# A change to a kernel

A Trainium2 kernel in Tile for eight cores. Each change is traced through the code before it is run; then its result is given, and at the end why.

## The inputs

From the reference program:

~~~python
kernel_name = 'mk_prb_d2_jaxref_r8_9c1601'
~~~

The reference program's inputs, by name, type and shape, before any split over the cores:

~~~text
L0_attn_hidden_states: bfloat16 [2, 1024, 256]
L0_attn_q_w: bfloat16 [256, 256]
L0_attn_q_b: bfloat16 [256]
L0_attn_k_w: bfloat16 [256, 256]
L0_attn_k_b: bfloat16 [256]
L0_attn_v_w: bfloat16 [256, 256]
L0_attn_v_b: bfloat16 [256]
L0_attn_o_w: bfloat16 [256, 256]
L0_attn_o_b: bfloat16 [256]
L0_ffn_W_up: bfloat16 [1024, 256]
L0_ffn_W_gate: bfloat16 [1024, 256]
L0_ffn_W_down: bfloat16 [256, 1024]
L1_attn_q_w: bfloat16 [256, 256]
L1_attn_k_w: bfloat16 [256, 256]
L1_attn_v_w: bfloat16 [256, 256]
L1_attn_q_b: bfloat16 [256]
L1_attn_k_b: bfloat16 [256]
L1_attn_v_b: bfloat16 [256]
L1_attn_out_w: bfloat16 [256, 256]
L1_attn_out_b: bfloat16 [256]
L1_ffn_SU_ug: bfloat16 [256]
L1_ffn_SU_dp: bfloat16 [1024]
L1_ffn_Wscale_ug: bfloat16 [2048]
L1_ffn_Wscale_dp: bfloat16 [256]
L1_ffn_W_up: bfloat16 [1024, 256]
L1_ffn_W_gate: bfloat16 [1024, 256]
L1_ffn_W_down: bfloat16 [256, 1024]
~~~

## The kernel

This version passes the check below.

~~~python
import ml_dtypes
import numpy as np
from concourse import mybir
import concourse.bass as bass
AF = mybir.ActivationFunctionType
OP = mybir.AluOpType
AX = mybir.AxisListType
BF = mybir.dt.bfloat16
F32 = mybir.dt.float32
ALL = ("core_a", "core_b", "hbm")
GROUPS = [list(range(8))]
def input_shard_spec():
    spec = {"L0_attn_hidden_states": ("core_a", ("core_b", "hbm"), None)}
    for n in ("L0_attn_q_w", "L0_attn_k_w", "L0_attn_v_w", "L0_attn_o_w",
              "L1_attn_q_w", "L1_attn_k_w", "L1_attn_v_w", "L1_attn_out_w",
              "L0_ffn_W_up", "L0_ffn_W_gate",
              "L1_ffn_W_up", "L1_ffn_W_gate", "L1_ffn_W_down"):
        spec[n] = (ALL, None)
    spec["L0_ffn_W_down"] = (None, ALL)
    spec["L1_ffn_Wscale_dp"] = (ALL,)
    return spec
def _hadamard(n):
    h = np.ones((1, 1), np.float32)
    while h.shape[0] < n:
        h = np.block([[h, h], [h, -h]])
    return h.astype(np.float32)
def kernel(tc, ins, outs):
    nc = tc.nc
    V, S, G, PE, SP = nc.vector, nc.scalar, nc.gpsimd, nc.tensor, nc.sync
    out = outs[0]
    of = out[:, :, :].flatten_outer_dims()
    p = np.arange(128)
    h128 = _hadamard(128)
    eye = np.eye(128, dtype=np.float32)
    blk = (p[:, None] // 16 == p[None, :] // 16).astype(np.float32)
    cst_a = nc.inline_tensor(np.concatenate([eye, -eye], 1).astype(ml_dtypes.bfloat16), name="cst_a")
    rep = ((p[:, None] % 32 == 16) & (p[:, None] // 32 == p[None, :] // 32)).astype(np.float32)
    cst_b = nc.inline_tensor(np.concatenate([blk, h128, -h128, rep], 1).astype(ml_dtypes.bfloat16), name="cst_b")
    inv = 1.0 / 10000.0 ** (np.arange(0, 16, 2, dtype=np.float32) / 16)
    ang = np.arange(1024, dtype=np.float32)[None, :] * inv[p % 8][:, None].astype(np.float32)
    sgn = np.where(p % 16 < 8, -1.0, 1.0)[:, None]
    rope = np.zeros((128, 4, 2, 256), np.float32)
    rope[:, :, 0, :] = np.cos(ang).reshape(128, 4, 256)
    rope[:, :, 1, :] = (np.sin(ang) * sgn).reshape(128, 4, 256)
    rope_d = nc.inline_tensor(rope.transpose(1, 0, 2, 3).copy(), name="rope_tab")
    ET = mybir.EngineType
    with tc.sbuf_pool(name="sb", bufs=1) as sb, \
            tc.manual_schedule(engines={ET.PE, ET.Activation, ET.DVE, ET.Pool, ET.SP}):
        def T(shape, dt, name):
            return sb.tile(shape, dt, name=name)
        def mm(o, l, r, first, last=False):
            PE.matmul(o, lhsT=l, rhs=r, start=first, stop=last, skip_group_check=True)
        def fl(ap):
            return ap.rearrange("p a b -> p (a b)")
        LQ, LK, SHIFT = 745.0, 330.0, 45.0
        gshape = {"efl": [128, 8, 6], "ekr": [128, 8, 512], "easum": [128, 8, 3], "e0": [128, 8, 8, 32], "e2u": [128, 8, 256], "e2g": [128, 8, 256],
                  "ekv": [128, 8, 34], "e2b": [128, 8, 256], "e1": [128, 12, 8, 32], "e3a": [128, 8, 512], "ek0": [128, 8, 256],
                  "ev": [128, 8, 512], "ek1": [128, 8, 256], "e3b": [128, 8, 256], "fin0": [128, 8, 256],
                  "fin1": [128, 8, 256], "fin2": [128, 8, 256]}
        gat = {n: T(sh, F32 if n in ("easum", "ekv", "efl") else BF, n) for n, sh in gshape.items()}
        cctx = tc.collective(replica_groups=GROUPS, shared_outs=[t[:] for t in gat.values()], sems=len(gat))
        cc = cctx.__enter__()
        gsem = dict(zip(gat, cc.sems))
        def bcast(n, src, pat="R p f -> S p R f", dst=None):
            dst = gat[n][:] if dst is None else dst
            cc.remote_dma_broadcast_einops(dst, src, remote_sem=gsem[n], repeat=pat)
            cc.wait_inc(gsem[n], 16, acquire=[dst])
        u0 = T([128, 3, 256], BF, "u0")
        SP.dma_start(out=u0[:, 0, :], in_=ins["L0_ffn_W_up"][:, :])
        SP.dma_start(out=u0[:, 1, :], in_=ins["L0_ffn_W_gate"][:, :])
        SP.dma_start(out=u0[:, 2, :].rearrange("p (t e) -> p t e", t=2),
                     in_=ins["L0_ffn_W_down"][:, :].rearrange("(t p) e -> p t e", p=128))
        ca = T([128, 256], BF, "ca")
        SP.dma_start(out=ca[:], in_=cst_a[:, :])
        wn0 = T([128, 256], BF, "wn0")
        x = T([128, 2, 256], BF, "x")
        SP.dma_start(out=x[:], in_=ins["L0_attn_hidden_states"][0, :, :].rearrange("(t p) d -> p t d", p=128))
        for i, n in enumerate(("q", "k", "v", "o")):
            (SP, SP, G, G)[i].dma_start(out=wn0[32 * i:32 * i + 32, :], in_=ins[f"L0_attn_{n}_w"][:, :])
        cbm = T([128, 512], BF, "cbm")
        ident, nident = ca[:, 0:128], ca[:, 128:256]
        mask, had, nhad = cbm[:, 0:128], cbm[:, 128:256], cbm[:, 256:384]
        rowb = T([128, 8, 256], BF, "rowb")
        V.memset(rowb[:], 0.0)
        rows = {}
        for i, n in enumerate(("L0_attn_k_b", "L0_attn_v_b", "L0_attn_q_b", "L0_attn_o_b", "L1_attn_k_b",
                               "L1_attn_v_b", "L1_attn_q_b", "L1_attn_out_b")):
            rows[n] = rowb[:, i, :]
        def row_dma(n):
            SP.dma_start(out=rows[n][0:1, :], in_=ins[n][:].unsqueeze(0))
        for n in ("L0_attn_k_b", "L0_attn_v_b", "L0_attn_q_b"):
            row_dma(n)
        wn1 = T([128, 256], BF, "wn1")
        for i, n in enumerate(("q", "k", "v", "out")):
            SP.dma_start(out=wn1[32 * i:32 * i + 32, :], in_=ins[f"L1_attn_{n}_w"][:, :])
        u1 = T([128, 2, 256], BF, "u1")
        brA = T([12, 128], BF, "brA")
        SP.dma_start(out=cbm[:], in_=cst_b[:, :])
        SP.dma_start(out=brA[2:4, :], in_=ins["L1_ffn_SU_ug"][:].rearrange("(t p) -> t p", t=2))
        SP.dma_start(out=brA[4:12, :], in_=ins["L1_ffn_SU_dp"][:].rearrange("(t p) -> t p", t=8))
        SP.dma_start(out=u1[:, 0, :], in_=ins["L1_ffn_W_up"][:, :])
        SP.dma_start(out=u1[:, 1, :], in_=ins["L1_ffn_W_gate"][:, :])
        for n in ("L0_attn_o_b", "L1_attn_k_b", "L1_attn_q_b", "L1_attn_v_b"):
            row_dma(n)
        pid_sp = SP.partition_id()
        cs = T([128, 2, 256], F32, "cs")
        pos = SP.snap(pid_sp % 4)
        SP.dma_start(out=cs[:].unsqueeze(0).rearrange("a p b c -> p a b c"),
                     in_=rope_d[bass.ds(pos, 1), :, :, :].rearrange("a p b c -> p a b c"))
        d1 = T([32, 1024], BF, "d1")
        SP.dma_start(out=d1[:], in_=ins["L1_ffn_W_down"][:, :])
        dsc = T([32, 1], BF, "dsc")
        SP.dma_start(out=dsc[:], in_=ins["L1_ffn_Wscale_dp"][:].unsqueeze(1))
        row_dma("L1_attn_out_b")
        wrm = T([128, 512], BF, "wrm")
        V.memset(wrm[:], 0.0)
        ones = T([128, 256], BF, "ones")
        V.memset(ones[:], 0.0)
        V.memset(ones[0:1, :], 1.0)
        rsw = T([128, 2, 256], BF, "rsw")
        V.memset(rsw[:], 0.0)
        onesf = T([128, 128], F32, "onesf")
        V.memset(onesf[:], 1.0)
        pwr = T([128, 2], F32, "pwr")
        V.memset(pwr[:], -0.5)
        epsc = T([128, 1], F32, "epsc")
        V.memset(epsc[:], 1e-6)
        shift = T([128, 1], F32, "shift")
        V.memset(shift[:], -SHIFT)
        tiny = T([128, 256], BF, "tiny")
        G.memset(tiny[:], 1e-36)
        va = T([128, 2, 2, 130], BF, "va")
        V.memset(va[:, :, :, 128:130], 1.0)
        pid_v = V.partition_id()
        b4 = V.snap((pid_v // 4) * 4)
        b41 = V.snap((pid_v // 4) * 4 + 1)
        dum = T([128, 1], F32, "dum")
        S.activation(dum[:], epsc[:], AF.Exp)
        psa = tc.psum_pool(name="psa", bufs=1)
        pa = psa.__enter__()
        nps = [0]
        def PS(bank, shape, dt, name):
            nps[0] += 1
            return pa.tile(shape, dt, name=name, tag=f"p{nps[0]}", bufs=1, offset=2048 * bank)
        def warm(n, cols=512, bank=7):
            w = PS(bank, [128, 512], F32, "w")
            for _ in range(n):
                mm(w[:, 0:cols], wrm[:, 0:128], wrm[:, 0:cols], True, True)
        asum = T([128, 3], F32, "asum")
        ajunk = T([128, 3, 256], BF, "ajunk")
        for i in range(3):
            S.activation(ajunk[:, i, :], u0[:, i, :], AF.Abs, accum_out=asum[:, i:i + 1])
        easum = gat["easum"]
        bcast("easum", asum[:])
        ln = {}
        def ln_stat(src, tag, t):
            if t == 0:
                ln[tag] = (T([128, 2, 2], F32, f"mv{tag}"), T([128, 2], F32, f"ve{tag}"), T([128, 2], F32, f"rs{tag}"))
            mv, ve, rs = ln[tag]
            st = T([128, 6], F32, f"st{tag}{t}")
            V.bn_stats(out=st[:], in_=src[t])
            V.bn_aggr(out=mv[:, t, :], in_=st[:])
            V.tensor_scalar(ve[:, t:t + 1], mv[:, t, 1:2], 1e-5, None, OP.add)
            G.tensor_tensor(rs[:, t:t + 1], ve[:, t:t + 1], pwr[:, 0:1], OP.pow)
        def ln_apply(src, tag, mid=None):
            mv, _, rs = ln[tag]
            xn = T([128, 2, 256], BF, f"xn{tag}")
            xt = T([128, 2, 256], BF, f"xt{tag}")
            pt = [PS((3, 4)[kt], [128, 2, 128], BF, f"pt{tag}{kt}") for kt in range(2)]
            for t in range(2):
                V.tensor_scalar(xn[:, t, :], src[t], mv[:, t, 0:1], rs[:, t:t + 1], OP.subtract, OP.mult)
                for kt in range(2):
                    PE.transpose(pt[kt][:, t, :], xn[:, t, 128 * kt:128 * kt + 128], ident)
                if t == 0 and mid:
                    mid()
            S.copy(xt[:, 0, :], fl(pt[0][:]))
            V.tensor_copy(xt[:, 1, :], fl(pt[1][:]))
            return xt
        xs = [x[:, t, :] for t in range(2)]
        warm(6)
        pw0 = PS(0, [128, 2, 128], BF, "pw0")
        for kt in range(2):
            PE.transpose(pw0[:, kt, :], wn0[:, 128 * kt:128 * kt + 128], ident)
        wt0 = T([128, 256], BF, "wt0")
        S.copy(wt0[:], fl(pw0[:]))
        e0 = gat["e0"]
        bcast("e0", wt0[:].rearrange("p (a c) -> p a c", c=32), "R p a c -> S p a R c")
        e0v = e0[:].rearrange("p (k m) r c -> p k m (r c)", k=2)
        ln_stat(xs, "0", 0)
        ln_stat(xs, "0", 1)
        warm(1)
        pas = PS(1, [128, 24], F32, "pas")
        mm(pas[:], onesf[:], fl(easum[:]), True, True)
        warm(5)
        tsum = T([128, 3], F32, "tsum")
        V.tensor_reduce(tsum[:], pas[:].rearrange("p (r c) -> p c r", c=3), AX.X, OP.add)
        scl = T([128, 3], F32, "scl")
        V.tensor_scalar(scl[:], tsum[:], 1.0 / 262144.0, 1e-8, OP.mult, OP.add)
        thr = T([128, 2, 3], F32, "thr")
        V.tensor_scalar(thr[:, 0, :], scl[:], 0.5, None, OP.mult)
        V.tensor_scalar(thr[:, 1, :], scl[:], -0.5, None, OP.mult)
        hs0 = thr[:, 0, 0:1]
        tq = T([128, 3, 2, 256], BF, "tq")
        wt2 = T([128, 3, 256], BF, "wt2")
        qps = {}
        def quant_a(i, bank):
            V.tensor_scalar(tq[:, i, 0, :], u0[:, i, :], thr[:, 0, i:i + 1], None, OP.is_gt)
            V.tensor_scalar(tq[:, i, 1, :], u0[:, i, :], thr[:, 1, i:i + 1], None, OP.is_lt)
            pw2 = qps[i] = PS(bank, [128, 2, 128], F32, "pw2")
            for h in range(2):
                mm(pw2[:, h, :], tq[:, i, 0, 128 * h:128 * h + 128], ident, h == 0)
                mm(pw2[:, h, :], tq[:, i, 1, 128 * h:128 * h + 128], nident, False, True)
        def quant_b(i):
            S.copy(wt2[:, i, :], fl(qps[i][:]))
            if i < 2:
                bcast(("e2u", "e2g")[i], wt2[:, i, :])
        quant_a(0, 2)
        quant_b(0)
        xt0 = ln_apply(xs, "0")
        e2 = [gat["e2u"][:].rearrange("p r (k c) -> p r k c", k=2), gat["e2g"][:].rearrange("p r (k c) -> p r k c", k=2)]
        e2b = gat["e2b"]
        h0 = T([128, 8, 256], BF, "h0")
        th = T([128, 4, 512], BF, "th")
        ta = T([128, 4, 512], BF, "ta")
        gg = T([128, 4, 512], BF, "gg")
        def ffn0_mm(i, fp, bank):
            pf = PS(bank, [128, 2, 256], F32, "pf")
            for f in range(2):
                for kt in range(2):
                    mm(pf[:, f, :], e2[i][:, 2 * fp + f, kt, :], xt0[:, kt, :], kt == 0 and f == 0, kt == 1)
            return pf
        ups = {}
        def ffn0_up(fp, bank):
            pf = ffn0_mm(0, fp, bank)
            S.activation(th[:, fp, :], fl(pf[:]), AF.Tanh, scale=hs0)
            ups[fp] = pf
        def ffn0_ta(fp):
            V.scalar_tensor_tensor(ta[:, fp, :], th[:, fp, :], 1.0, fl(ups[fp][:]), OP.add, OP.mult)
        def ffn0_gate_a(fp, bank):
            pf = ffn0_mm(1, fp, bank)
            S.activation(gg[:, fp, :], fl(pf[:]), AF.Copy, scale=cprod[:])
        def ffn0_gate_b(fp):
            V.tensor_tensor(fl(h0[:, 2 * fp:2 * fp + 2, :]), ta[:, fp, :], gg[:, fp, :], OP.mult)
        pk = [PS((1, 7)[t], [128, 256], F32, f"pk{t}") for t in range(2)]
        pv0 = PS(3, [128, 2, 256], F32, "pv0")
        mk = T([128, 2, 256], F32, "mk")
        kp = T([128, 2, 256], BF, "kp")
        for t in range(2):
            mm(pk[t][:], ones[:, 0:128], rows["L0_attn_k_b"], True)
            for kt in range(2):
                mm(pk[t][:], xt0[:, kt, 128 * t:128 * t + 128], e0v[:, kt, 1, :], False, kt == 1)
            S.activation(mk[:, t, :], pk[t][:], AF.Relu, scale=-1.0)
        quant_a(1, 5)
        quant_b(1)
        quant_a(2, 6)
        for t in range(2):
            mm(pv0[:, t, :], ones[:, 0:128], rows["L0_attn_v_b"], t == 0)
            for kt in range(2):
                mm(pv0[:, t, :], xt0[:, kt, 128 * t:128 * t + 128], e0v[:, kt, 2, :], False, kt == 1)
        for t in range(2):
            S.activation(mk[:, t, :], mk[:, t, :], AF.Exp, scale=-1.0)
            V.scalar_tensor_tensor(kp[:, t, :], pk[t][:], 0.0, mk[:, t, :], OP.max, OP.add)
        S.copy(va[:, :, :, 0:128], pv0[:].rearrange("p t (m c) -> p t m c", m=2))
        quant_b(2)
        par = T([128, 2], F32, "par")
        pm = mask.rearrange("p (a b) -> p a b", b=32)
        for e in range(2):
            V.tensor_reduce(par[:, e:e + 1], pm[:, :, 16 * e:16 * e + 1].rearrange("p a b -> p (a b)"), AX.X, OP.max)
        pid_g = G.partition_id()
        wsc = ins["L1_ffn_Wscale_ug"][:].rearrange("(a r p) -> a r p", a=2, r=8)
        G.dma_start(out=brA[0:2, :].unsqueeze(1), in_=wsc[:, bass.ds(pid_g, 1), :])
        cprod = T([128, 1], F32, "cprod")
        ffn0_up(0, 2)
        ffn0_up(1, 0)
        G.tensor_scalar(cprod[:], scl[:, 0:1], scl[:, 1:2], scl[:, 2:3], OP.mult, OP.mult)
        G.tensor_scalar(cprod[:], cprod[:], 0.5, None, OP.mult)
        pw1 = PS(3, [128, 2, 128], BF, "pw1")
        for kt in range(2):
            PE.transpose(pw1[:, kt, :], wn1[:, 128 * kt:128 * kt + 128], ident)
        wt1 = T([128, 2, 192], BF, "wt1")
        S.copy(wt1[:, :, 0:128], pw1[:])
        wsrc = pw1[:, :, 0:64].rearrange("p k (g a d) -> p k g a d", a=2, d=8)
        wsv = wt1[:, :, 128:192].rearrange("p k (g a d) -> p k g a d", a=2, d=8)
        for a in range(2):
            S.copy(wsv[:, :, :, a, :], wsrc[:, :, :, 1 - a, :])
        pc = PS(1, [128, 2, 130], F32, "pc")
        for t in range(2):
            for m in range(2):
                mm(pc[:, m, :], kp[:, t, 128 * m:128 * m + 128], va[:, t, m, :], m == 0 and t == 0, t == 1)
        kvm = T([128, 2, 128], F32, "kvm")
        V.tensor_tensor(kvm[:], pc[:, :, 0:128], mask.unsqueeze(1).to_broadcast([128, 2, 128]), OP.mult)
        kvs = T([128, 2, 17], F32, "kvs")
        V.tensor_copy(kvs[:, :, 16:17], pc[:, :, 128:129])
        V.tensor_reduce(kvs[:, :, 0:16], kvm[:].rearrange("p m (h e) -> p m e h", h=8), AX.X, OP.add)
        ekv = gat["ekv"]
        bcast("ekv", fl(kvs[:]))
        bcast("e2b", wt2[:, 2, :])
        e1 = gat["e1"]
        e1v = e1[:].rearrange("p (k m) r c -> p k m (r c)", k=2)
        bcast("e1", wt1[:].rearrange("p a (m c) -> p (a m) c", c=32), "R p a c -> S p a R c")
        ffn0_ta(0)
        warm(1, 512, 6)
        ffn0_ta(1)
        pq = PS(4, [128, 2, 256], F32, "pq")
        for m in range(2):
            mm(pq[:, m, :], rows["L0_attn_q_b"][:, 128 * m:128 * m + 128], ones[:, :], m == 0)
            for kt in range(2):
                mm(pq[:, m, :], e0v[:, kt, 0, 128 * m:128 * m + 128], xt0[:, kt, :], False, kt == 1)
        mq = T([128, 2, 256], F32, "mq")
        rq = T([128, 2, 256], F32, "rq")
        qp = T([128, 2, 256], BF, "qp")
        S.activation(mq[:], pq[:], AF.Relu, scale=-1.0)
        warm(1, 256, 6)
        ffn0_up(2, 5)
        S.activation(mq[:], mq[:], AF.Exp, scale=-1.0)
        S.activation(rq[:], pq[:], AF.Relu)
        G.tensor_tensor(fl(qp[:]), fl(rq[:]), fl(mq[:]), OP.add)
        warm(1, 512, 6)
        ffn0_ta(2)
        ffn0_up(3, 3)
        warm(1, 512, 6)
        pcb = PS(7, [128, 12], BF, "pcb")
        PE.transpose(pcb[:], brA[:], ident[0:12, 0:12])
        cb = T([128, 12], F32, "cb")
        S.copy(cb[:], pcb[:])
        su_ug, su_dp = cb[:, 2:4], cb[:, 4:12]
        du = T([128, 2, 128], BF, "du")
        for i in range(2):
            G.tensor_scalar(du[:, i, :], ident, cb[:, i:i + 1], (1.0 / 32.0, 1.0 / 16.0)[i], OP.mult, OP.mult)
        dscf = T([32, 1], F32, "dscf")
        G.tensor_scalar(dscf[:], dsc[:], 1.0 / 32.0, None, OP.mult)
        dd = T([32, 32], BF, "dd")
        G.tensor_scalar(dd[:], ident[0:32, 0:32], dscf[:], None, OP.mult)
        for i, n in enumerate(("L1_attn_k_b", "L1_attn_q_b")):
            for a in range(2):
                G.tensor_copy(rsw[0:1, i, :].rearrange("p (g a d) -> p g a d", a=2, d=8)[:, :, a, :],
                              rows[n][0:1, :].rearrange("p (g a d) -> p g a d", a=2, d=8)[:, :, 1 - a, :])
        ffn0_gate_a(0, 2)
        ffn0_gate_a(1, 0)
        ffn0_gate_a(2, 5)
        y0 = [PS((6, 7)[t], [128, 256], F32, f"y0{t}") for t in range(2)]
        for t in range(2):
            mm(y0[t][:], ones[:, 0:128], rows["L0_attn_o_b"], True)
            mm(y0[t][:], ident, x[:, t, :], False)
        def ffn0_down(fs, ts=(0, 1)):
            for f in fs:
                for t in ts:
                    mm(y0[t][:], h0[:, f, 128 * t:128 * t + 128], e2b[:, f, :], False, f == 7)
        kvt = T([128, 34], F32, "kvt")
        V.tensor_reduce(kvt[:], ekv[:, bass.ds(b4, 4), :].rearrange("p r f -> p f r"), AX.X, OP.add)
        kbd = T([128, 2, 8, 17], BF, "kbd")
        V.tensor_tensor(kbd[:], mask.rearrange("p (h e) -> p h e", h=8)[:, :, 0].unsqueeze(1).unsqueeze(3).to_broadcast([128, 2, 8, 17]),
                        kvt[:].rearrange("p (m f) -> p m f", m=2).unsqueeze(2).to_broadcast([128, 2, 8, 17]), OP.mult)
        ffn0_ta(3)
        ffn0_gate_b(0)
        an = T([128, 2, 256], BF, "an")
        rz0 = T([128, 2, 16], F32, "rz0")
        pn = []
        for t in range(2):
            pn.append(PS((1, 4)[t], [128, 16, 17], F32, f"pn{t}"))
            for m in range(2):
                mm(pn[t][:, 8 * m:8 * m + 8, :], qp[:, m, 128 * t:128 * t + 128], kbd[:, m, :, :], m == 0, True)
        ffn0_gate_a(3, 3)
        for t in range(2):
            V.tensor_scalar(rz0[:, t, :], pn[t][:, :, 16], 1e-6, None, OP.add)
        ffn0_gate_b(1)
        for t in range(2):
            V.reciprocal(rz0[:, t, :], rz0[:, t, :])
        for t in range(2):
            V.tensor_tensor(an[:, t, :].rearrange("p (h e) -> p h e", h=16), pn[t][:, :, 0:16],
                            rz0[:, t, :].unsqueeze(2).to_broadcast([128, 16, 16]), OP.mult)
        ffn0_down(range(2))
        pu1 = PS(0, [128, 4, 128], F32, "pu1")
        for i in range(2):
            for kt in range(2):
                mm(pu1[:, 2 * i + kt, :], u1[:, i, 128 * kt:128 * kt + 128], du[:, i, :], i == 0 and kt == 0, True)
        ut = T([128, 4, 128], BF, "ut")
        S.copy(ut[:], pu1[:])
        utv = ut[:].rearrange("p (i k) c -> p i k c", i=2)
        ffn0_down(range(2, 4))
        pat = PS(1, [128, 2, 256], BF, "pat")
        for t in range(2):
            for m in range(2):
                PE.transpose(pat[:, m, 128 * t:128 * t + 128], an[:, t, 128 * m:128 * m + 128], ident)
        ffn0_gate_b(2)
        ffn0_gate_b(3)
        at0 = T([128, 2, 256], BF, "at0")
        V.tensor_copy(at0[:], pat[:])
        ffn0_down(range(4, 6))
        for t in range(2):
            ffn0_down(range(6, 8), (t,))
            for m in range(2):
                mm(y0[t][:], at0[:, m, 128 * t:128 * t + 128], e0v[:, m, 3, :], False, m == 1)
        pd1 = PS(5, [128, 8, 32], F32, "pd1")
        for t in range(8):
            mm(pd1[:, t, :], d1[:, 128 * t:128 * t + 128], dd[:], t == 0, True)
        dt_ = T([128, 256], BF, "dt_")
        S.copy(dt_[:], fl(pd1[:]))
        ph1 = PS(2, [128, 2, 2, 128], F32, "ph1")
        for k2 in range(2):
            for kt in range(2):
                mm(ph1[:, :, k2, :], nhad if (k2 == 1 and kt == 1) else had, utv[:, :, kt, :], k2 == 0 and kt == 0, kt == 1)
        wt3 = T([128, 2, 2, 128], BF, "wt3")
        for k2 in range(2):
            S.activation(wt3[:, :, k2, :], ph1[:, :, k2, :], AF.Copy, scale=su_ug[:, k2:k2 + 1])
        e3a = gat["e3a"]
        e3av = e3a[:].rearrange("p r (i k c) -> p r i k c", i=2, k=2)
        ys = [y0[t][:] for t in range(2)]
        ln_stat(ys, "1", 0)
        ln_stat(ys, "1", 1)
        bcast("e3a", wt3[:].rearrange("p a b c -> p (a b c)"))
        vb = T([128, 8, 16, 32], BF, "vb")
        G.memset(vb[:, :, :, 16:32], 0.0)
        G.memset(vb[:, :, :, 16:17], 1.0)
        warm(2, 512, 0)
        wa = T([128, 256], F32, "wa")
        def down_first():
            warm(1, 512, 0)
            ph2 = PS(0, [128, 256], F32, "ph2")
            mm(ph2[:], had, dt_[:], True, True)
            S.copy(wa[:], ph2[:])
            proj_b(pq0, 0, "L1_attn_q_b", 0)
        x1 = T([128, 2, 256], F32, "x1")
        def half(pp, j):
            return pp[j][:] if isinstance(pp, list) else pp[:, j, :]
        def proj_b(pp, mi, n, m):
            bs = (rows[n], rsw[:, 1 - mi, :])
            for j in range(2):
                mm(half(pp, j), bs[j][:, 128 * m:128 * m + 128], ones[:, :], j == 0 or isinstance(pp, list))
        def proj(pp, mi, m):
            for j, mm_ in enumerate((mi, mi + 4)):
                for kt in range(2):
                    mm(half(pp, j), e1v[:, kt, mm_, 128 * m:128 * m + 128], xt1[:, kt, :], False, kt == 1)
        pk0 = [PS((5, 1)[j], [128, 256], F32, f"pk0{j}") for j in range(2)]
        pq0 = PS(2, [128, 2, 256], F32, "pq0")
        proj_b(pk0, 1, "L1_attn_k_b", 0)
        xt1 = ln_apply(ys, "1", down_first)
        kT = T([128, 2, 256], BF, "kT")
        qT = T([128, 2, 256], BF, "qT")
        ek = [gat["ek0"], gat["ek1"]]
        ev = gat["ev"]
        def rope_a(pp):
            ra = sb.tile([128, 2, 256], F32, name="ra", tag="ra", bufs=2)
            V.tensor_tensor(ra[:], pp[:], cs[:], OP.mult)
            return ra
        def ropes(dst, pp, m):
            ra = sb.tile([128, 2, 256], F32, name="ra", tag="ra", bufs=2)
            if isinstance(pp, list):
                for j in range(2):
                    V.tensor_tensor(ra[:, j, :], pp[j][:], cs[:, j, :], OP.mult)
            else:
                V.tensor_tensor(ra[:], pp[:], cs[:], OP.mult)
            V.tensor_tensor(dst[:, m, :], ra[:, 0, :], ra[:, 1, :], OP.add)
        sq = T([128, 2, 2, 256], BF, "sq")
        kg = T([128, 2, 256], BF, "kg")
        def norms(m, i, bank):
            n2 = PS(bank, [128, 256], F32, "n2")
            mm(n2[:], mask, sq[:, m, i, :], True, True)
            return n2
        def kgate(m, bank):
            n2 = norms(m, 0, bank)
            V.scalar_tensor_tensor(kg[:, m, :], n2[:], LK, kT[:, m, :], OP.is_le, OP.mult)
            return n2
        qm = T([128, 2, 2, 2, 128], BF, "qm")
        plim = T([128, 2], F32, "plim")
        for e in range(2):
            G.tensor_scalar(plim[:, e:e + 1], par[:, e:e + 1], LQ + 1.0, -1.0, OP.mult, OP.add)
        def qsquare(m):
            V.tensor_tensor(sq[:, m, 1, :], qT[:, m, :], qT[:, m, :], OP.mult)
        def qmask(m, n2):
            for e in range(2):
                V.scalar_tensor_tensor(qm[:, m, :, e, :], n2[:].rearrange("p (t c) -> p t c", t=2), plim[:, e:e + 1],
                                       qT[:, m, :].rearrange("p (t c) -> p t c", t=2), OP.is_le, OP.mult)
        for t in range(2):
            mm(y0[t][:], ones[:, 0:128], rows["L1_attn_out_b"], False)
        proj(pk0, 1, 0)
        ropes(kT, pk0, 0)
        S.activation(sq[:, 0, 0, :], pk0[0][:], AF.Square)
        proj(pq0, 0, 0)
        S.activation(sq[:, 0, 1, :], pq0[:, 0, :], AF.Square)
        kgate(0, 3)
        bcast("ek0", kg[:, 0, :])
        pv = PS(1, [128, 2, 256], F32, "pv")
        for t in range(2):
            mm(pv[:, t, :], ones[:, 0:128], rows["L1_attn_v_b"], t == 0)
            for kt in range(2):
                mm(pv[:, t, :], xt1[:, kt, 128 * t:128 * t + 128], e1v[:, kt, 2, :], False, kt == 1)
        vn = T([128, 2, 256], BF, "vn")
        n2q = norms(0, 1, 4)
        S.copy(vn[:], pv[:])
        for t in range(2):
            S.copy(x1[:, t, :], y0[t][:])
        bcast("ev", fl(vn[:]))
        wt4 = T([128, 8, 32], BF, "wt4")
        def down_second():
            wb = T([128, 256], F32, "wb")
            src, dst = wa, wb
            for g in (1, 2, 4):
                sv = src[:].rearrange("p (a b c) -> p a b c", b=2, c=32 * g)
                dv = dst[:].rearrange("p (a b c) -> p a b c", b=2, c=32 * g)
                G.tensor_tensor(dv[:, :, 0, :], sv[:, :, 0, :], sv[:, :, 1, :], OP.add)
                G.tensor_tensor(dv[:, :, 1, :], sv[:, :, 0, :], sv[:, :, 1, :], OP.subtract)
                src, dst = dst, src
            G.tensor_tensor(wt4[:], src[:].rearrange("p (t c) -> p t c", t=8),
                            su_dp.unsqueeze(2).to_broadcast([128, 8, 32]), OP.mult)
        down_second()
        pk1 = PS(0, [128, 2, 256], F32, "pk1")
        proj_b(pk1, 1, "L1_attn_k_b", 1)
        proj(pk1, 1, 1)
        ropes(qT, pq0, 0)
        qmask(0, n2q)
        rk1 = rope_a(pk1)
        h1 = T([128, 8, 256], BF, "h1")
        th1 = T([128, 8, 256], BF, "th1")
        gt1 = T([128, 8, 256], BF, "gt1")
        pgs = {}
        def ffn1_gate(h, bank):
            pf = PS(bank, [128, 2, 256], F32, "pg")
            for f in range(2):
                for kt in range(2):
                    mm(pf[:, f, :], e3av[:, 2 * h + f, 1, kt, :], xt1[:, kt, :], kt == 0 and f == 0, kt == 1)
            S.activation(fl(th1[:, 2 * h:2 * h + 2, :]), fl(pf[:]), AF.Tanh, scale=0.5)
            pgs[h] = pf
        def ffn1_silu(h):
            V.scalar_tensor_tensor(fl(gt1[:, 2 * h:2 * h + 2, :]), fl(th1[:, 2 * h:2 * h + 2, :]), 1.0, fl(pgs[h][:]), OP.add, OP.mult)
        kb = [(T([128, 1, 2, 128], BF, f"kba{m}"), T([128, 3, 2, 128], BF, f"kbb{m}")) for m in range(2)]
        def kcopy(m):
            V.tensor_copy(kb[m][0][:].rearrange("p r t c -> p r (t c)"), ek[m][:, bass.ds(b4, 1), :])
            V.tensor_copy(kb[m][1][:].rearrange("p r t c -> p r (t c)"), ek[m][:, bass.ds(b41, 3), :])
        def vcopy():
            for t in range(2):
                V.tensor_copy(vb[:].rearrange("p (r t) h c -> p r t h c", t=2)[:, :, t, :, 0:16],
                              ev[:, bass.ds(b4, 4), 256 * t:256 * t + 256].rearrange("p r (h c) -> p r h c", h=16))
        for g in (1, 2, 3, 0):
            ffn1_gate(g, 4 + g)
        kcopy(0)
        for g in (1, 2, 3, 0):
            ffn1_silu(g)
        y1 = None
        pus = [None] * 4
        def ffn1_up(u):
            f, kt = u // 2, u % 2
            h = f // 2
            if u % 4 == 0:
                pus[h] = PS((7, 6)[h % 2], [128, 2, 256], F32, "pu")
            mm(pus[h][:, f % 2, :], e3av[:, f, 0, kt, :], xt1[:, kt, :], u % 4 == 0, kt == 1)
            if u % 4 == 3:
                V.tensor_tensor(h1[:, 2 * h:2 * h + 2, :], gt1[:, 2 * h:2 * h + 2, :], pus[h][:], OP.mult)
        e3b = gat["e3b"]
        e3bv = e3b[:].rearrange("p r (t c) -> p r t c", t=8)
        def ffn1_down(i):
            nonlocal y1
            if i == 0:
                y1 = PS(6, [128, 2, 256], F32, "y1")
            t, f = i // 8, i % 8
            mm(y1[:, t, :], h1[:, f, 128 * t:128 * t + 128], e3bv[:, :, f, :], i == 0)
        pq1 = [None]
        def q1(j):
            if j == 0:
                pq1[0] = PS(5, [128, 2, 256], F32, "pq1")
            bs = (rows["L1_attn_q_b"], rsw[:, 1, :])
            mm(pq1[0][:, j, :], bs[j][:, 128:256], ones[:, :], j == 0)
            for kt in range(2):
                mm(pq1[0][:, j, :], e1v[:, kt, 4 * j, 128:256], xt1[:, kt, :], False, kt == 1)
            if j == 1:
                ropes(qT, pq1[0], 1)
                qsquare(1)
        gat_e = gat["efl"]
        flg = T([128, 1], mybir.dt.int32, "flg")
        safe = T([128, 1], F32, "safe")
        mx = T([128, 6], F32, "mx")
        fmx = T([128, 4], F32, "fmx")
        limt = T([128, 2, 2], F32, "limt")
        G.memset(limt[:, :, 0], LK)
        G.memset(limt[:, :, 1], LQ)
        bad = T([128, 5], BF, "bad")
        G.memset(bad[:], 0.0)
        kbar = T([128, 2], F32, "kbar")
        kbm = T([128, 2, 8], BF, "kbm")
        mn = T([8, 1], F32, "mn")
        cnt = T([128, 1], F32, "cnt")
        wop = T([128, 4, 256], BF, "wop")
        G.memset(wop[:], 0.0)
        wopv = wop[:].rearrange("p (m j) e -> p m j e", m=2)
        for jp in range(2):
            for c in range(4):
                h16 = 16 * (4 * jp + c)
                SP.dma_start(out=wopv[32 * c:32 * c + 16, :, jp, :], in_=e1v[h16:h16 + 16, :, 3, :])
        all1 = T([128, 128], BF, "all1")
        G.memset(all1[:], 1.0)
        hm = T([128, 8], F32, "hm")
        G.tensor_copy(hm[:], mask.rearrange("p (h e) -> p h e", h=8)[:, :, 0])
        def peak():
            n2 = PS(6, [128, 2, 256], F32, "n2p")
            mm(fl(n2[:]), mask, fl(sq[:, 0, :, :]), True, True)
            n2k.append(n2)
        def spread():
            V.tensor_reduce(mx[:, 4:6], kT[:], AX.X, OP.add)
            bcast("efl", mx[:])
            bcast("ekr", fl(kT[:]))
        def flags_a():
            V.tensor_reduce(fmx[:], gat_e[:, :, 0:4].rearrange("p r c -> p c r"), AX.X, OP.max)
            V.tensor_tensor(bad[:, 0:4], fmx[:], fl(limt[:]), OP.is_gt)
            V.tensor_reduce(kbar[:], gat_e[:, bass.ds(b4, 4), 4:6].rearrange("p r c -> p c r"), AX.X, OP.add)
            V.tensor_tensor(kbm[:], hm[:].unsqueeze(1).to_broadcast([128, 2, 8]),
                            kbar[:].unsqueeze(2).to_broadcast([128, 2, 8]), OP.mult)
        def flags_b():
            pm = PS(4, [8, 2, 256], F32, "pm")
            for m in range(2):
                mm(pm[:, m, :], kbm[:, m, :], qT[:, m, :], m == 0, True)
            V.tensor_reduce(mn[:], fl(pm[:]), AX.X, OP.min)
            V.tensor_scalar(bad[0:8, 4:5], mn[:], (SHIFT - 79.0) * 4.0 * 1024.0, None, OP.is_lt)
        def flags_c():
            pb = PS(4, [128, 5], F32, "pb")
            mm(pb[:], all1[:], bad[:], True, True)
            V.tensor_reduce(cnt[:], pb[:], AX.X, OP.add)
            V.tensor_scalar(safe[:], cnt[:], 0.5, None, OP.is_lt)
            V.tensor_scalar(flg[:], cnt[:], 0.5, None, OP.is_gt)
        reg = None
        def exact_flag():
            nonlocal reg
            reg = nc.values_load(flg[0:1, 0:1], min_val=0, max_val=1,
                                 skip_runtime_bounds_check_because="a flag, 0 or 1")
        def exact():
            with tc.If(reg > 0):
                kbu = T([128, 2, 1024], BF, "kbu")
                ekr = gat["ekr"][:].rearrange("p r (m c) -> p r m c", m=2)
                for m in range(2):
                    V.tensor_copy(kbu[:, m, :].rearrange("p (r c) -> p r c", r=4), ekr[:, bass.ds(b4, 4), m, :])
                oall = T([128, 32, 16], BF, "oall")
                with tc.For_i(0, 32) as i:
                    exact_head(kbu, oall, i)
                pt = PS(7, [128, 2, 256], BF, "ptx")
                for b in range(4):
                    PE.transpose(pt[:, b // 2, 128 * (b % 2):128 * (b % 2) + 128], fl(oall[:, 8 * b:8 * b + 8, :]), ident)
                ats = T([128, 2, 256], BF, "ats")
                V.tensor_copy(ats[:], pt[:])
                for t in range(2):
                    for m in range(2):
                        mm(y1[:, t, :], ats[:, m, 128 * t:128 * t + 128], e1v[:, m, 3, :], False)
        def exact_head(kbu, oall, i):
            h, mt, m = i % 8, i // 8, i // 16
            qh = sb.tile([128, 128], BF, name="qh", tag="qh")
            V.tensor_scalar(qh[:], fl(qT[:])[:, bass.ds(mt * 128, 128)], hm[:, bass.ds(h, 1)], None, OP.mult)
            ps = PS(0, [128, 1024], F32, "sx")
            for j in range(2):
                mm(ps[:, 512 * j:512 * j + 512], qh[:], kbu[:, bass.ds(m, 1), 512 * j:512 * j + 512].rearrange("p a c -> p (a c)"), True, True)
            nm = sb.tile([128, 2], F32, name="nm", tag="nm")
            V.tensor_reduce(nm[:, 0:1], ps[:], AX.X, OP.max)
            V.tensor_scalar(nm[:, 1:2], nm[:, 0:1], -0.25, None, OP.mult)
            px = sb.tile([128, 1024], BF, name="px", tag="px")
            S.activation(px[:], ps[:], AF.Exp, scale=0.25, bias=nm[:, 1:2])
            pt = PS(2, [128, 8, 128], BF, "ptp")
            for b in range(8):
                PE.transpose(pt[:, b, :], px[:, 128 * b:128 * b + 128], ident)
            pts = sb.tile([128, 8, 128], BF, name="pts", tag="pts")
            V.tensor_copy(pts[:], pt[:])
            o = PS(3, [128, 32], F32, "ox")
            for b in range(8):
                mm(o[:], pts[:, b, :], vb[:, b, bass.ds(h + m * 8, 1), :].rearrange("p a c -> p (a c)"), b == 0, b == 7)
            rz = sb.tile([128, 1], F32, name="rzx", tag="rzx")
            V.reciprocal(rz[:], o[:, 16:17])
            V.tensor_scalar(oall[:, bass.ds(i, 1), :], o[:, 0:16].unsqueeze(1), rz[:], None, OP.mult)
        tiles = ((0, 128), (128, 64), (192, 64))
        chunks = [(ti, m, jp, kc) for ti in range(3) for m in range(2) for jp in range(2) for kc in range((4, 2, 2)[ti])]
        prs = [None] * 32
        po, ost = {}, {}
        onek = T([128, 32], BF, "onek")
        G.memset(onek[:], 1.0)
        def scores(ci):
            ti, m, jp, kc = chunks[ci]
            q0, qw = tiles[ti]
            nk = 256 // qw
            s = PS(2 * (ci % 2), [128, 2, nk, 2 * qw], F32, "s")
            for kk in range(nk):
                b = kc * nk + kk
                for j in range(2):
                    r0 = 32 * (2 * jp + j)
                    mm(s[:, j, kk, :], kb[m][min(b // 2, 1)][r0:r0 + 32, max(b // 2 - 1, 0), b % 2, :],
                       qm[r0:r0 + 32, m, q0 // 128, :, q0 % 128:q0 % 128 + qw], kk == 0, True)
            prs[ci] = sb.tile([128, 2, nk, 2, qw], BF, name="pr", tag="pr", bufs=7)
            S.activation(prs[ci][:].rearrange("p a b c d -> p (a b c d)"),
                         s[:].rearrange("p a b c -> p (a b c)"), AF.Exp, scale=0.25, bias=-SHIFT)
        def values(ci):
            ti, m, jp, kc = chunks[ci]
            qw = tiles[ti][1]
            nk = 256 // qw
            if ti < 2:
                if jp == 0 and kc == 0:
                    po[ti, m] = PS(4 + m, [128, 2, qw], F32, "po")
                o, z = po[ti, m][:, jp, :], None
            else:
                if kc == 0 and (m == 1 or jp == 0):
                    po[ti, m, jp] = PS((4, 4, 5, 7)[2 * m + jp], [128, 2, 2 - m, qw], F32, "po2")
                t = po[ti, m, 0 if m == 0 else jp]
                o, z = t[:, 0, jp * (1 - m), :], t[:, 1, jp * (1 - m), :]
            fresh = ti < 2 and kc == 0 and jp == 0
            if ti == 2 and kc == 0 and (jp == 0 or m == 1):
                n = 2 * (2 - m) * qw
                mm(t[:].rearrange("p a b c -> p (a b c)"), ones[:, 0:128], tiny[:, 0:n], True)
            for kk in range(nk):
                b = kc * nk + kk
                last = b == 7
                for j in range(2):
                    for e in range(2):
                        c = 2 * j + e
                        mm(o[32 * c:32 * c + 32, :], vb[:, b, 8 * m + 4 * jp + c, :], prs[ci][:, j, kk, e, :],
                           fresh and kk == 0, last)
                if z is not None and m == 1:
                    for j in range(2):
                        for e in range(2):
                            c = 2 * j + e
                            mm(z[32 * c:32 * c + 32, :], onek[:], prs[ci][:, j, kk, e, :], False, last)
        def norm_a(ti, m):
            o = T([128, 2, tiles[ti][1]], BF, f"oT{ti}{m}")
            V.tensor_copy(o[:], po[ti, m][:])
            ost[ti, m] = o
        def norm_b(ti, m):
            qw = tiles[ti][1]
            pt = PS(4 + m, [qw, 2, 4, 32], BF, "pto")
            for g in range(2):
                PE.transpose(pt[:, g, :, :].rearrange("p a b -> p (a b)"), ost[ti, m][:, g, :], ident)
            rz = T([qw, 2, 4], F32, f"rz{ti}{m}")
            V.tensor_scalar(rz[:], pt[:, :, :, 16], 1e-36, None, OP.max)
            V.reciprocal(rz[:], rz[:])
            on = T([qw, 2, 4, 16], BF, f"on{ti}{m}")
            V.scalar_tensor_tensor(on[:], pt[:, :, :, 0:16], safe[0:qw, :], rz[:].unsqueeze(3).to_broadcast([qw, 2, 4, 16]),
                                   OP.mult, OP.mult)
            ost[ti, m] = on
        def norm_c(ti, m):
            qw = tiles[ti][1]
            pt = PS(4 + m, [128, qw], BF, "ptc")
            PE.transpose(pt[:], ost[ti, m][:].rearrange("p a b c -> p (a b c)"), ident[0:qw, 0:qw])
            ot = T([128, qw], BF, f"ot{ti}{m}")
            V.tensor_copy(ot[:], pt[:])
            ost[ti, m] = ot
        def yrows(ti):
            q0, qw = tiles[ti]
            return slice(q0 % 128, q0 % 128 + qw), q0 // 128
        def norm_d(ti, m):
            r, t = yrows(ti)
            mm(y1[r, t, :], ost[ti, m][:], e1v[:, m, 3, :], False, m == 1)
        def z_copy(jp):
            ob = T([128, 64], BF, f"ob{jp}")
            V.tensor_copy(ob[:], po[2, 0, 0][:, 0, jp, :])
            ost[2, 0, jp] = ob
        def z_spread(jp):
            mm(po[2, 0, 0][:, 1, jp, :], cbm[:, 384:512], ost[2, 0, jp][:], False)
        def norm_z(m, jp):
            t, i = (po[2, 0, 0], jp) if m == 0 else (po[2, 1, jp], 0)
            rz = T([128, 64], F32, f"rzz{m}{jp}")
            V.reciprocal(rz[:], t[:, 1, i, :])
            at = T([128, 64], BF, f"at{m}{jp}")
            V.scalar_tensor_tensor(at[:], t[:, 0, i, :], safe[:], rz[:], OP.mult, OP.mult)
            ost[2, m, jp] = at
        def norm_y(m, jp):
            r, t = yrows(2)
            mm(y1[r, t, :], ost[2, m, jp][:], wop[:, 2 * m + jp, :], False, m == 1 and jp == 1)
        def store(ti):
            r, t = yrows(ti)
            qw = tiles[ti][1]
            res = T([128, 256], BF, f"res{ti}")
            V.tensor_tensor(res[r, :], y1[r, t, :], x1[r, t, :], OP.add)
            f = gat[f"fin{ti}"]
            bcast(f"fin{ti}", res[r, :], dst=f[r, :, :])
            SP.dma_start(out=of.rearrange("(r t p) d -> t p r d", t=256 // qw, p=qw)[tiles[ti][0] // qw], in_=f[r, :, :])
        side = {i: [] for i in range(34)}
        def kadd():
            V.tensor_tensor(kT[:, 1, :], rk1[:, 0, :], rk1[:, 1, :], OP.add)
            V.tensor_tensor(sq[:, 1, 0, :], kT[:, 1, :], kT[:, 1, :], OP.mult)
        side[1].append(kadd)
        n2k = []
        def k1():
            n2k.append(kgate(1, 7))
            bcast("ek1", kg[:, 1, :])
            bcast("e3b", fl(wt4[:]))
        def q1m():
            n2 = norms(1, 1, 5)
            qmask(1, n2)
            V.tensor_reduce(mx[:, 2:3], n2k[1][:], AX.X, OP.max)
            kcopy(1)
            V.tensor_reduce(mx[:, 0:2], n2k[0][:], AX.X, OP.max)
            V.tensor_reduce(mx[:, 3:4], n2[:], AX.X, OP.max)
            spread()
        side[1].append(lambda: q1(0))
        side[3].append(k1)
        side[5].append(q1m)
        side[2].append(lambda: q1(1))
        for u in range(16):
            side[(7, 7, 7, 9, 9, 9, 11, 11, 11, 13, 13, 15, 15, 15, 17, 17)[u]].append(lambda u=u: ffn1_up(u))
        for i in range(16):
            side[(19, 19, 19, 21, 21, 21, 23, 23, 23, 25, 25, 27, 27, 27, 29, 29)[i]].append(lambda i=i: ffn1_down(i))
        for c0, ti, m in ((10, 0, 0), (18, 0, 1), (22, 1, 0), (26, 1, 1)):
            for d, fn in ((0, norm_a), (6 if c0 == 10 else 1, norm_b), (7 if c0 == 10 else 3 - ti, norm_c)):
                side[c0 + d].append(lambda fn=fn, ti=ti, m=m: fn(ti, m))
        side[3].insert(0, peak)
        side[11].append(flags_a)
        side[13].insert(0, flags_b)
        side[15].insert(0, flags_c)
        side[16].append(exact_flag)
        side[21].insert(0, exact)
        side[25] += [lambda: norm_d(0, 0), lambda: norm_d(0, 1), lambda: store(0)]
        side[29] += [lambda: norm_d(1, 0), lambda: norm_d(1, 1), lambda: store(1)]
        side[28].append(lambda: z_copy(0))
        side[29] += [lambda: z_spread(0), lambda: norm_z(0, 0)]
        side[30].append(lambda: z_copy(1))
        done = 0
        for ci in range(32):
            scores(ci)
            if ci == 1:
                vcopy()
            if (ci % 2 == 0 and ci >= 4) or ci == 31:
                while done < (31 if ci == 31 else ci - 1):
                    values(done)
                    if done == 29:
                        z_spread(1)
                        norm_z(0, 1)
                        norm_z(1, 0)
                    done += 1
            if ci in (0, 2, 5):
                warm((2, 0, 1, 1, 1, 1)[ci], (384, 384, 384, 0, 0, 256)[ci], (3, 6, 6, 6, 6, 5)[ci])
            for fn in side[ci]:
                fn()
        values(31)
        norm_y(0, 0)
        norm_y(0, 1)
        norm_y(1, 0)
        norm_z(1, 1)
        norm_y(1, 1)
        store(2)
        psa.__exit__(None, None, None)
        cctx.__exit__(None, None, None)
~~~

## The check

Each version is built for the chip and then run in the instruction-level simulator with its race detector on. The run must end, and the outputs must be finite and agree with the reference within bounds. A version can fail by a data race, a semaphore race, a deadlock, NaN or inf, wrong values, a read of memory that it has not written, or a refusal by the build. The simulator fills memory that was never written with NaN and refuses most reads of bytes that still belong to an earlier tile. Tile gives a tile its slot at its first write; tiles of one tag take their slots in the order in which the code first writes them, while other ready work may be reordered; a deadlock over slots is found when the kernel is built.

## Change 1, to the kernel above

~~~diff
--- before.py
+++ after.py
@@ -453,13 +453,19 @@
             V.tensor_tensor(dst[:, m, :], ra[:, 0, :], ra[:, 1, :], OP.add)
         sq = T([128, 2, 2, 256], BF, "sq")
         kg = T([128, 2, 256], BF, "kg")
+        pair = []
         def norms(m, i, bank):
-            n2 = PS(bank, [128, 256], F32, "n2")
-            mm(n2[:], mask, sq[:, m, i, :], True, True)
+            if m == 0:
+                n2 = PS(bank, [128, 256], F32, "n2")[:]
+            else:
+                if i == 0:
+                    pair.append(PS(bank, [128, 2, 256], F32, "n2"))
+                n2 = pair[0][:, i, :]
+            mm(n2, mask, sq[:, m, i, :], m == 0 or i == 0, True)
             return n2
         def kgate(m, bank):
             n2 = norms(m, 0, bank)
-            V.scalar_tensor_tensor(kg[:, m, :], n2[:], LK, kT[:, m, :], OP.is_le, OP.mult)
+            V.scalar_tensor_tensor(kg[:, m, :], n2, LK, kT[:, m, :], OP.is_le, OP.mult)
             return n2
         qm = T([128, 2, 2, 2, 128], BF, "qm")
         plim = T([128, 2], F32, "plim")
@@ -469,7 +475,7 @@
             V.tensor_tensor(sq[:, m, 1, :], qT[:, m, :], qT[:, m, :], OP.mult)
         def qmask(m, n2):
             for e in range(2):
-                V.scalar_tensor_tensor(qm[:, m, :, e, :], n2[:].rearrange("p (t c) -> p t c", t=2), plim[:, e:e + 1],
+                V.scalar_tensor_tensor(qm[:, m, :, e, :], n2.rearrange("p (t c) -> p t c", t=2), plim[:, e:e + 1],
                                        qT[:, m, :].rearrange("p (t c) -> p t c", t=2), OP.is_le, OP.mult)
         for t in range(2):
             mm(y0[t][:], ones[:, 0:128], rows["L1_attn_out_b"], False)
@@ -552,7 +558,7 @@
             nonlocal y1
             if i == 0:
                 y1 = PS(6, [128, 2, 256], F32, "y1")
-            t, f = i // 8, i % 8
+            t, f = 1 - i // 8, i % 8
             mm(y1[:, t, :], h1[:, f, 128 * t:128 * t + 128], e3bv[:, :, f, :], i == 0)
         pq1 = [None]
         def q1(j):
@@ -605,13 +611,13 @@
             V.tensor_tensor(kbm[:], hm[:].unsqueeze(1).to_broadcast([128, 2, 8]),
                             kbar[:].unsqueeze(2).to_broadcast([128, 2, 8]), OP.mult)
         def flags_b():
-            pm = PS(4, [8, 2, 256], F32, "pm")
+            pm = PS(6, [8, 2, 256], F32, "pm")
             for m in range(2):
                 mm(pm[:, m, :], kbm[:, m, :], qT[:, m, :], m == 0, True)
             V.tensor_reduce(mn[:], fl(pm[:]), AX.X, OP.min)
             V.tensor_scalar(bad[0:8, 4:5], mn[:], (SHIFT - 79.0) * 4.0 * 1024.0, None, OP.is_lt)
         def flags_c():
-            pb = PS(4, [128, 5], F32, "pb")
+            pb = PS(5, [128, 5], F32, "pb")
             mm(pb[:], all1[:], bad[:], True, True)
             V.tensor_reduce(cnt[:], pb[:], AX.X, OP.add)
             V.tensor_scalar(safe[:], cnt[:], 0.5, None, OP.is_lt)
@@ -662,7 +668,8 @@
             V.reciprocal(rz[:], o[:, 16:17])
             V.tensor_scalar(oall[:, bass.ds(i, 1), :], o[:, 0:16].unsqueeze(1), rz[:], None, OP.mult)
         tiles = ((0, 128), (128, 64), (192, 64))
-        chunks = [(ti, m, jp, kc) for ti in range(3) for m in range(2) for jp in range(2) for kc in range((4, 2, 2)[ti])]
+        chunks = [(ti, m, jp, kc) for ti, m in ((1, 0), (0, 0), (1, 1), (0, 1), (2, 0), (2, 1))
+                  for jp in range(2) for kc in range((4, 2, 2)[ti])]
         prs = [None] * 32
         po, ost = {}, {}
         onek = T([128, 32], BF, "onek")
@@ -687,7 +694,7 @@
             nk = 256 // qw
             if ti < 2:
                 if jp == 0 and kc == 0:
-                    po[ti, m] = PS(4 + m, [128, 2, qw], F32, "po")
+                    po[ti, m] = PS((5, 4)[ti], [128, 2, qw], F32, "po")
                 o, z = po[ti, m][:, jp, :], None
             else:
                 if kc == 0 and (m == 1 or jp == 0):
@@ -717,7 +724,7 @@
             ost[ti, m] = o
         def norm_b(ti, m):
             qw = tiles[ti][1]
-            pt = PS(4 + m, [qw, 2, 4, 32], BF, "pto")
+            pt = PS(7, [qw, 2, 4, 32], BF, "pto")
             for g in range(2):
                 PE.transpose(pt[:, g, :, :].rearrange("p a b -> p (a b)"), ost[ti, m][:, g, :], ident)
             rz = T([qw, 2, 4], F32, f"rz{ti}{m}")
@@ -729,7 +736,7 @@
             ost[ti, m] = on
         def norm_c(ti, m):
             qw = tiles[ti][1]
-            pt = PS(4 + m, [128, qw], BF, "ptc")
+            pt = PS(7, [128, qw], BF, "ptc")
             PE.transpose(pt[:], ost[ti, m][:].rearrange("p a b c -> p (a b c)"), ident[0:qw, 0:qw])
             ot = T([128, qw], BF, f"ot{ti}{m}")
             V.tensor_copy(ot[:], pt[:])
@@ -775,12 +782,12 @@
             bcast("ek1", kg[:, 1, :])
             bcast("e3b", fl(wt4[:]))
         def q1m():
-            n2 = norms(1, 1, 5)
+            n2 = norms(1, 1, 7)
             qmask(1, n2)
-            V.tensor_reduce(mx[:, 2:3], n2k[1][:], AX.X, OP.max)
+            V.tensor_reduce(mx[:, 2:3], n2k[1], AX.X, OP.max)
             kcopy(1)
             V.tensor_reduce(mx[:, 0:2], n2k[0][:], AX.X, OP.max)
-            V.tensor_reduce(mx[:, 3:4], n2[:], AX.X, OP.max)
+            V.tensor_reduce(mx[:, 3:4], n2, AX.X, OP.max)
             spread()
         side[1].append(lambda: q1(0))
         side[3].append(k1)
@@ -790,17 +797,17 @@
             side[(7, 7, 7, 9, 9, 9, 11, 11, 11, 13, 13, 15, 15, 15, 17, 17)[u]].append(lambda u=u: ffn1_up(u))
         for i in range(16):
             side[(19, 19, 19, 21, 21, 21, 23, 23, 23, 25, 25, 27, 27, 27, 29, 29)[i]].append(lambda i=i: ffn1_down(i))
-        for c0, ti, m in ((10, 0, 0), (18, 0, 1), (22, 1, 0), (26, 1, 1)):
-            for d, fn in ((0, norm_a), (6 if c0 == 10 else 1, norm_b), (7 if c0 == 10 else 3 - ti, norm_c)):
-                side[c0 + d].append(lambda fn=fn, ti=ti, m=m: fn(ti, m))
+        for ti, m, slots in ((1, 0, (6, 16, 17)), (0, 0, (14, 18, 19)), (1, 1, (18, 20, 21)), (0, 1, (26, 27, 28))):
+            for slot, fn in zip(slots, (norm_a, norm_b, norm_c)):
+                side[slot].append(lambda fn=fn, ti=ti, m=m: fn(ti, m))
         side[3].insert(0, peak)
         side[11].append(flags_a)
         side[13].insert(0, flags_b)
         side[15].insert(0, flags_c)
         side[16].append(exact_flag)
         side[21].insert(0, exact)
-        side[25] += [lambda: norm_d(0, 0), lambda: norm_d(0, 1), lambda: store(0)]
-        side[29] += [lambda: norm_d(1, 0), lambda: norm_d(1, 1), lambda: store(1)]
+        side[25] += [lambda: norm_d(1, 0), lambda: norm_d(1, 1), lambda: store(1)]
+        side[29] += [lambda: norm_d(0, 0), lambda: norm_d(0, 1), lambda: store(0)]
         side[28].append(lambda: z_copy(0))
         side[29] += [lambda: z_spread(0), lambda: norm_z(0, 0)]
         side[30].append(lambda: z_copy(1))
~~~

### Trace

1. Hunks in order.
- `norms`: m=0 keeps its own tile but returns an AP. m=1 opens one `[128, 2, 256]` F32 tile, exactly one bank, at i=0 and reuses it at i=1 with `start` false.
- `kgate`, `qmask`: take the AP.
- `ffn1_down`: the t=1 half comes first.
- `flags_b`: bank 4 to 6. `flags_c`: bank 4 to 5.
- `chunks`: order becomes (1,0), (0,0), (1,1), (0,1), (2,0), (2,1).
- `values`: `po` bank is 5 for ti=0 and 4 for ti=1.
- `norm_b`, `norm_c`: always bank 7.
- `q1m`: bank argument 7, with AP reads.
- `side`: new slots for norm_a/b/c; `store(1)` goes to 25 and `store(0)` to 29.

2. Chunk numbers. (1,0) has 2 jp × 2 kc = ci 0-3; (0,0) is 4-11; (1,1) is 12-15; (0,1) is 16-23; (2,0) is 24-27; (2,1) is 28-31. The total is 32, matching `prs = [None] * 32`. The last eight are as before, so `done == 29` and the z slots 28-30 keep their meaning.

3. When values run: `while done < ci - 1` at even ci ≥ 4. ci 4 runs 0,1,2; ci 6 runs 3,4; ci 14 runs 11,12; ci 18 runs 15,16; ci 26 runs 23,24; ci 30 runs 27,28; ci 31 runs 29,30; then 31. Does each norm_a follow its last value? (1,0): value 3 at ci 6, slot 6. (0,0): value 11 at ci 14, slot 14. (1,1): value 15 at ci 18, slot 18. (0,1): value 23 at ci 26, slot 26. `values` precedes the `for fn in side[ci]` loop in each trip, so all four copy finished sums.

4. Is bank 5 shared while live? `warm` at ci=5 takes `(3, 6, 6, 6, 6, 5)[5]` = bank 5. A `po` opened there at ci 4 would be caught in mid-life. `(5, 4)[ti]` gives po[1,0] bank 4, and po[0,0], bank 5, is first written by values(4) at ci 6. `pq1` was last read in side[2]. The warm tile fits between them.

5. Rest of bank 5: po[0,0] is last read in side[14]. `pb` is written and reduced in side[15]. po[0,1] opens with values(16) at ci 18 and is read in side[26]. po[2,1,0] opens with values(28) at ci 30. The lives are disjoint in program order.

6. Bank 4: n2q and gate 0 are consumed before the chunk loop. po[1,0] lives from ci 4 to side[6], po[1,1] from values(12) at ci 14 to side[18], and po[2,0,0] opens with values(24) at ci 26. The old `pm` and `pb` at sides 13 and 15 would have hit po[1,1]'s neighbourhood, but they have moved away.

7. Bank 6: `peak` writes in side[3], read in side[5]. pus[1] is u=4..7, at sides 9, 9, 11, 11, read at u=7. `pm` is in side[13]. pus[3] is u=12..15, at sides 15, 15, 17, 17. y1 opens in side[19]. `pm` falls in the gap, and its reduce to `mn` is in the same function.

8. Bank 7: gate 3 is read by `ffn1_silu`; the pair tile runs from side[3] to side[5]; pus[0] covers sides 7-9; pus[2] is u=8..11, at sides 11, 13, 13, 15. Then norm_b/norm_c come at 16, 17, 18, 19, 20, 21, with `ptx` of `exact` at the head of side[21], before norm_c(1,1) and after norm_b(1,1)'s reads at 20. norm_b/norm_c(0,1) are at 27 and 28. po[2,1,1] opens with values(30) in trip 31. No tile is touched after its successor starts.

9. Pair accumulation bits. i=0 runs with start true at M=128, and per the Trainium skill's PSUM page that clears the bits of the whole 2 KiB bank in all four quadrants. i=1 writes columns 256-511 with start false: those bits are clear, so it overwrites. Nothing else writes bank 7 in sides 3-5. The i=1 matmul on PE follows VectorE's `kgate` read of the same bank; Tile's bank tracking orders that pair.

10. Types in the pair: is any `n2` still used as a tile? `n2k[0]` is the `peak` tile, since side[3] has `peak` inserted first, and it is read with `[:]`. `n2k[1]` is the AP from `kgate`. `n2q` reaches `qmask`, which now calls `n2.rearrange` on an AP of 256 columns split as t=2. All of these are valid forms.

11. y1. ffn1_down(0) starts the bank on t=1 columns and clears t=0's bits as well. t=1 needs i=0..7, at sides 19, 19, 19, 21, 21, 21, 23, 23. `norm_d(1, ·)` and `store(1)` in side[25] use rows 0:64 of t=1, complete by then, and are appended after ffn1_down 9 and 10. t=0 needs i=8..15, ending in side[29] ahead of the `norm_d(0, ·)` entries appended later. `exact` at 21 adds to both halves with start false: on t=0 its first matmul overwrites and i=8 at side 23 then accumulates. No other start=True touches bank 6 after 19. `store(2)` reads rows 64:128 of t=1 at the end, after norm_y.

12. Norm inputs. `safe` is written in side[15], and the first norm_b is in side[16]. norm_c(1,0) at 17 and norm_c(1,1) at 21 precede 25. norm_c(0,0) at 19 and norm_c(0,1) at 28 precede 29. In side[18] norm_b(0,0) comes before norm_a(1,1), with separate `ost` keys.

13. Scores inputs. ci 0-3 read qm[:, 0, 1, :, 0:64], written by `qmask(0, n2q)`, and kb[0] from `kcopy(0)`, both before the loop. For m=1, the first scores are at ci 12; `qmask(1)` and `kcopy(1)` run in side[5]. With qw=64, nk=4, each j half of `s` is 4×128 = 512 columns, one bank, started at kk=0. `vcopy` at ci 1 precedes values(0) at ci 4.

14. po starts. With jp=0, kc=0, kk=0, each c starts its own quadrant. jp=1 finds clear bits on its own columns and overwrites. `prs` tiles are still 1024 elements, and at most about five are live against `bufs=7`.

15. Broadcast order: fin1 is sent before fin0 on every core. `gsem` gives each its own semaphore, waited for 16 on its own destination slice. Output rows are disjoint, so the swap crosses nothing.

16. Could some queue wait on a later instruction? Every dependency and every bank handover above points backward in program order, and engines are issued in that order under the manual schedule. No cycle shows.

17. Weighing. No fault was found. The riskiest new access is the bank 5 sequence around the unchanged warm at ci=5, closed by `PS((5, 4)[ti], ...)`, which places the early po[1,0] in bank 4. Next is the start-false second norm in bank 7, closed by `m == 0 or i == 0` starting the bank on the first half. The version is expected to pass.

Verdict before the run: it passes the check (chance of passing: 90 in 100).

### Result

The version passed the check.

## Why change 1 passed

A near version deadlocked:

~~~text
concourse.bass_interp.DeadlockException: Deadlock detected!
Tile pb_1056 (needed by I-1057, InstMatmult from kernel.py::52) is waiting for a slot of tag 'p83' of pool 'psa' (bufs=1); live tiles on the bytes of that tag's free slots: po_1026.
If tiles on the same bytes must be live at the same time, give one of them other bytes, for example with offset= or a larger ring window.
Core 0, ins I-1058, InstTensorReduce from kernel.py::622 deadlocked waiting for instruction I-1057, InstMatmult from kernel.py::52 to complete in instruction I-1058
[cut]
~~~

From that version to this one:

~~~diff
--- before.py
+++ after.py
@@ -612,5 +612,5 @@
                             kbar[:].unsqueeze(2).to_broadcast([128, 2, 8]), OP.mult)
         def flags_b():
-            pm = PS(4, [8, 2, 256], F32, "pm")
+            pm = PS(6, [8, 2, 256], F32, "pm")
             for m in range(2):
                 mm(pm[:, m, :], kbm[:, m, :], qT[:, m, :], m == 0, True)
@@ -618,5 +618,5 @@
             V.tensor_scalar(bad[0:8, 4:5], mn[:], (SHIFT - 79.0) * 4.0 * 1024.0, None, OP.is_lt)
         def flags_c():
-            pb = PS(4, [128, 5], F32, "pb")
+            pb = PS(5, [128, 5], F32, "pb")
             mm(pb[:], all1[:], bad[:], True, True)
             V.tensor_reduce(cnt[:], pb[:], AX.X, OP.add)
~~~

The order of `chunks` now puts (1,1) at ci 12 to 15. The loop `while done < ... ci - 1` runs `values(12)` in trip 14, which opens po[1,1] in bank 4 by `PS((5, 4)[ti], ...)`. Its last value is `values(15)` in trip 18, and `norm_a(1, 1)` reads it in side[18]. `flags_c` runs in side[15], inside that life.

The near version had `pb = PS(4, [128, 5], F32, "pb")`. The message says `pb_1056` waits for a slot while `po_1026`, likely po[1,1], is live on its bytes. The matmuls and the copy that would finish that tile stand later in the manual order than `pb`'s matmul, so the reduce I-1058 waits on I-1057 for ever. The rule comes from the message and code: a tile at a fixed `offset` gets its bytes only after the previous holder's last use, and under the manual order that use must not stand behind work that waits for the new tile.

`PS(5, ...)` keeps it right: po[0,0] is copied out in side[14], and po[0,1] opens with `values(16)` in trip 18. In the kernel before the change, bank 4 was free at side[15], because po[0,0] was copied in side[10] and po[0,1] used bank `4 + m` = 5.

The move of `pm` was not what this deadlock needed: in side[13], bank 4 lies between po[1,0], copied in side[6], and `values(12)` in trip 14. That variant alone is not run.

On a chip. No chip run of this version is shown, and a pass in the simulator leaves that open.

The trace in hindsight. Step 5 decided it: `pb` in side[15] lies between two lives in bank 5. Step 6 is false for one tile: "The old `pm` and `pb` at sides 13 and 15 would have hit po[1,1]'s neighbourhood". Only `pb` at side 15 meets po[1,1], live from trip 14 to side[18]; `pm` at side 13 falls in bank 4's gap after side[6]. The step also left the `pb` conflict vague, and step 17 named the warm at ci=5 as the riskiest place instead. The other counts, recounted from `chunks` and `side`, hold. The pass settles the doubts on bank lives, the pair tile and the y1 order for the simulator; whether the run entered the `exact` arm is not shown.

To carry over. When work is reordered around PSUM tiles pinned by `offset=` under a manual schedule, list for each small tile that stayed in place which accumulator now holds its bank, from first write to last read, and check that this last read comes earlier in program order.
